# A change to a kernel

A Trainium2 kernel in Tile. Each change is traced through the code before it is run; then its result is given, and at the end why.

## The inputs

The reference program's inputs, by name, type and shape:

~~~text
x: float32 [12500, 256]
src: int32 [212500]
dst: int32 [212500]
edge_weight: float32 [212500]
L0_gnn_W: float32 [256, 256]
L0_gnn_b: float32 [256]
L0_ffn_gate_w: float32 [256, 8]
L0_ffn_gate_b: float32 [8]
L0_ffn_w1: float32 [8, 256, 1024]
L0_ffn_b1: float32 [8, 1024]
L0_ffn_w2: float32 [8, 1024, 256]
L0_ffn_b2: float32 [8, 256]
~~~

## The kernel

This version passes the check below. Parts that the changes do not touch are left out, as marked.

~~~python
from contextlib import ExitStack
import concourse.bass as bass
import concourse.tile as tile
from concourse import mybir
from concourse.bass import ds, ts
from concourse.masks import make_identity
from concourse._compat import with_exitstack
F32 = mybir.dt.float32
I32 = mybir.dt.int32
U8 = mybir.dt.uint8
AF = mybir.ActivationFunctionType
ALU = mybir.AluOpType
AX = mybir.AxisListType
PSUM = bass.MemoryType.PSUM
DRAM = bass.MemoryType.DRAM
P = 128
N = 12500
D = 256
E = 8
F = 1024
C = 1954
NE = 212500
J = 8
NG = (NE + P * J - 1) // (P * J)
CH = 8
EPS = 1e-5
FLT_MAX = 3.4028234663852886e38
SKIP = 1 << 20
FULL = N // P
TAIL = N - FULL * P
NT = FULL + 1
CHUNKS = [(t, CH, P) for t in range(0, 88, CH)] + [(88, 5, P), (93, 4, P), (FULL, 1, TAIL)]
LCH = [(t, min(CH, FULL - t), P) for t in range(0, FULL, CH)] + [(FULL, 1, TAIL)]
RW = D + 4
PE_ = (C + P - 1) // P
NP_ = E * PE_
FILL = float(1 << 20)
SLOTS = [(2, n) for n in (0, 3, 4, 4, 4, 4, 4, 4, 4, 2)] + [(1, n) for n in (10, 4, 3)]
assert len(SLOTS) == len(CHUNKS) - 1
LEFT = 24
LEAD = 16
AHEAD = 8
LOADED = 20
PACE = {1: 2.3, 2: 3.0}
RB = 5
RAW = RB * len(LCH)
KT = (NE + P - 1) // P
G = 15
GE = G * P
GROUPS = [(k, min(G, KT - k)) for k in range(0, KT, G)]
NGR = len(GROUPS)
PER = NE // N
MARGIN = 768
def groups_of(t):
    return range(max(0, (P * PER * t - MARGIN) // GE),
                 min(NGR - 1, (P * PER * (t + 1) + MARGIN - 1) // GE) + 1)
SLOPE = GE / PER
LOW = -(MARGIN - 1) / PER
HIGH = (GE + MARGIN) / PER
# ... lines 60 to 64 left out
def gnn_moe_kernel(ctx: ExitStack, tc: tile.TileContext, x, src, dst, ew, wT, gb, gate_w, gate_b,
                   w1, b1, w2, b2, out):
    nc = tc.nc
    consts = ctx.enter_context(tc.tile_pool(name="consts", bufs=1))
    dram = ctx.enter_context(tc.tile_pool(name="dram", bufs=1, space=DRAM))
    feat = dram.tile([N, D], F32, name="feat")
    buf = dram.tile([(NP_ + 2) * P, RW], F32, name="buf")
    ident = consts.tile([P, P], F32, name="ident")
    make_identity(nc, ident)
    ones = consts.tile([P, P], F32, name="ones")
    nc.vector.memset(ones, 1.0)
    cols = consts.tile([P, P], F32, name="cols")
    nc.gpsimd.iota(cols, pattern=[[1, P]], base=0, channel_multiplier=0,
                   allow_small_or_imprecise_dtypes=True)
    pcol = consts.tile([P, 1], F32, name="pcol")
    nc.gpsimd.iota(pcol, pattern=[[1, 1]], base=0, channel_multiplier=1,
                   allow_small_or_imprecise_dtypes=True)
    tokc = consts.tile([P, NT], F32, name="tokc")
    nc.gpsimd.iota(tokc, pattern=[[P, NT]], base=0, channel_multiplier=1,
                   allow_small_or_imprecise_dtypes=True)
    upto = consts.tile([P, P], F32, name="upto")
    nc.vector.tensor_scalar(upto, cols, pcol, None, op0=ALU.is_ge)
    before = consts.tile([P, P], F32, name="before")
    nc.vector.tensor_scalar(before, cols, pcol, None, op0=ALU.is_lt)
    mine = consts.tile([P, E], F32, name="mine")
    lo = consts.tile([P, E], F32, name="lo")
    nc.vector.tensor_scalar(mine, cols[:, :E], float(PE_), pcol, op0=ALU.mult, op1=ALU.is_le)
    nc.vector.tensor_scalar(lo, cols[:, :E], 1.0, float(PE_), op0=ALU.add, op1=ALU.mult)
    nc.vector.tensor_scalar(lo, lo, pcol, None, op0=ALU.is_gt)
    nc.vector.tensor_mul(mine, mine, lo)
    page_of = consts.tile([P, 2], F32, name="page_of")
    page0 = consts.tile([P, 1], F32, name="page0")
    tmp8 = consts.tile([P, E], F32, name="tmp8")
    nc.vector.tensor_mul(tmp8, mine, cols[:, :E])
    nc.vector.tensor_reduce(page_of[:, 1:2], tmp8, axis=AX.X, op=ALU.add)
    nc.vector.tensor_scalar(page_of[:, 0:1], pcol, float(P), -float(NP_ * P), op0=ALU.mult,
                            op1=ALU.add)
    nc.vector.tensor_scalar(page0, page_of[:, 1:2], -float(PE_), pcol, op0=ALU.mult, op1=ALU.add)
    nc.vector.tensor_scalar(page0, page0, float(P), None, op0=ALU.mult)
    even = consts.tile([P, 1], F32, name="even")
    nc.vector.tensor_reduce(even, ident.rearrange("p (q a) -> p a q", a=2)[:, 0, :], axis=AX.X,
                            op=ALU.add)
    pair_of = consts.tile([P, 2], F32, name="pair_of")
    nc.vector.tensor_scalar(pair_of, page_of, even, None, op0=ALU.mult)
    need = consts.tile([P, 1], F32, name="need")
    nc.vector.tensor_scalar(need, even, float(P), float(P), op0=ALU.mult, op1=ALU.add)
    n_bad = consts.tile([1, 1], I32, name="n_bad")
    gb_sb = consts.tile([P, D], F32, name="gb_sb")
    wT_sb = consts.tile([P, 2, D], F32, name="wT_sb")
    gw_sb = consts.tile([P, 2, E], F32, name="gw_sb")
    gateb_sb = consts.tile([P, E], F32, name="gateb_sb")
    keep = ctx.enter_context(tc.tile_pool(name="keep", bufs=1))
    run = keep.tile([P, E], F32, name="run")
    posted = keep.tile([P, 1], F32, name="posted")
    place_of = keep.tile([P, 1], F32, name="place_of")
    listed = keep.tile([P, 1], F32, name="listed")
    taken = keep.tile([P, 1], F32, name="taken")
    left_i = keep.tile([1, 1], I32, name="left_i")
    def load_rows(t, src_rows, t0, nt, rows, eng):
        eng.dma_start(t[:rows, :nt, :],
                      src_rows[t0 * P:t0 * P + nt * rows, :].rearrange("(j p) d -> p j d", p=rows))
    def store_rows(dst_rows, t, t0, nt, rows, eng):
        return eng.dma_start(
            dst_rows[t0 * P:t0 * P + nt * rows, :].rearrange("(j p) d -> p j d", p=rows),
            t[:rows, :nt, :])
    def ln_new(pool, n=CH):
        return pool.tile([P, n, 6], F32, name="bn"), pool.tile([P, n, 2], F32, name="mv")
    def ln_stats(ln, x_, j, rows):
        nc.vector.bn_stats(ln[0][:rows, j, :], x_)
        nc.vector.bn_aggr(ln[1][:rows, j, :], ln[0][:rows, j, :])
    def ln_root(pool, v, n, rows):
        s = pool.tile([P, n], F32, name="sd")
        nc.scalar.activation(s[:rows, :], v[:rows, :], AF.Sqrt)
        return s
    def ln_inverse(pool, v, s, n, rows):
        r = pool.tile([P, n], F32, name="rs")
        nc.vector.reciprocal(r[:rows, :], s[:rows, :])
        q = pool.tile([P, n], F32, name="rq")
        nc.vector.tensor_mul(q[:rows, :], r[:rows, :], r[:rows, :])
        nc.vector.tensor_mul(q[:rows, :], q[:rows, :], v[:rows, :])
        nc.vector.tensor_scalar(q[:rows, :], q[:rows, :], -0.5, 1.5, op0=ALU.mult, op1=ALU.add)
        nc.vector.tensor_mul(r[:rows, :], r[:rows, :], q[:rows, :])
        return r
    def ln_scale(pool, ln, nt, rows):
        v = pool.tile([P, nt], F32, name="ve")
        nc.vector.tensor_scalar_add(v[:rows, :], ln[1][:rows, :nt, 1], EPS)
        yield
        s = ln_root(pool, v, nt, rows)
        yield
        return ln_inverse(pool, v, s, nt, rows)
    def through(g):
        while True:
            try:
                next(g)
            except StopIteration as e:
                return e.value
    def ln_apply(xn, x_, ln, r, j, rows):
        nc.vector.tensor_scalar(xn, x_, ln[1][:rows, j, 0:1], r[:rows, j:j + 1], op0=ALU.subtract,
                                op1=ALU.mult)
    class Ffn:
        def __init__(self, p3, p4, ps_m, ps_t, ps_h, ps_y):
            self.p3, self.p4 = p3, p4
            self.ps_m, self.ps_t, self.ps_h, self.ps_y = ps_m, ps_t, ps_h, ps_y
            self.puts, self.sends, self.loads = [], [], []
            self.paired = False
            self.before = None
            nc.vector.memset(run, 0.0)
            nc.vector.memset(posted, 0.0)
            nc.vector.memset(place_of, -1.0)
            nc.vector.memset(listed, 0.0)
            nc.vector.memset(taken, 0.0)
        def fill(self):
            fill = self.p3.tile([P, RW], F32, name="fill", bufs=1)
            nc.vector.memset(fill, FILL)
            v = buf.rearrange("(a p) d -> p a d", p=P)
            for a in range(0, NP_ + 2, 10):
                n = min(10, NP_ + 2 - a)
                nc.sync.dma_start(v[:, a:a + n, :], fill[:, None, :].to_broadcast([P, n, RW]))
                yield
        def psum(self, name):
            return self.ps_m.tile([P, 512], F32, name="ms")
        def route(self, rt, ln, t0, nt, rows):
            p3 = self.p3
            yield
            r = yield from ln_scale(p3, ln, nt, rows)
            o = store_rows(out, rt[:, :, :D], t0, nt, rows, nc.scalar)
            for i in self.sends:
                tc.declare_no_dep(o.ins, i.ins, reason="pages hold tokens of earlier chunks")
            lgs = p3.tile([P, CH, E], F32, name="lgs")
            xn = {}
            def normal(j):
                xn[j] = p3.tile([P, D], F32, name="xn1", bufs=3)
                ln_apply(xn[j][:rows, :], rt[:rows, j, :D], ln, r, j, rows)
# ... lines 198 to 203 left out
            for j in range(nt):
                if j + 2 < nt:
                    normal(j + 2)
                pt = self.ps_t.tile([P, 512], F32, name="pT")
# ... lines 208 to 210 left out
                xT = p3.tile([P, 2, P], F32, name="xT", bufs=3)
# ... lines 212 to 220 left out
            def small(name, last=E, dt=F32):
                t = p3.tile([P, CH, last], dt, name=name)
                return t[:rows, :nt, :]
            def along(t):
                return t.to_broadcast([rows, nt, E])
            def per_e(t):
                return t[:rows, None, :].to_broadcast([rows, nt, E])
# ... lines 228 to 269 left out
            def put(j):
                s = nc.gpsimd.indirect_dma_start(
                    out=buf[:, :], out_offset=bass.IndirectOffsetOnAxis(ap=to[:, j, :], axis=0),
                    in_=rt[:rows, j, :], in_offset=None, bounds_check=NP_ * P - 1, oob_is_err=False)
                for i in self.puts:
                    if i is not self.before:
                        tc.declare_no_dep(s.ins, i.ins, reason="each token has a row of its own")
                for i in self.loads:
                    tc.declare_no_dep(s.ins, i.ins, reason="pages that are read are full")
                self.puts.append(s)
                self.before = s
            self.put = [(put, j) for j in range(nt)]
        def split(self):
            back = self.p3.tile([P, 1], F32, name="back")
            nc.vector.tensor_tensor(back, place_of, taken, op=ALU.is_ge)
            nc.vector.tensor_sub(posted, posted, back)
            nc.vector.tensor_copy(listed, taken)
        def listing(self, of, n, count=False):
# ... lines 288 to 291 left out
            c8 = p3.tile([P, E], F32, name="c8")
            nc.vector.tensor_mul(c8, run, mine)
            c = p3.tile([P, 1], F32, name="c1")
            nc.vector.tensor_reduce(c, c8, axis=AX.X, op=ALU.add)
            nc.vector.tensor_scalar(c, c, float(C), page0, op0=ALU.min, op1=ALU.subtract)
            new = p3.tile([P, 1], F32, name="new")
# ... lines 298 to 301 left out
            if of == 2:
                one = p3.tile([P, 1], F32, name="one")
# ... lines 304 to 309 left out
            at = p3.tile([P, 1], F32, name="at")
# ... lines 311 to 314 left out
            oh = p3.tile([P, 32], F32, name="ohp")
# ... lines 316 to 324 left out
            li = p3.tile([1, 2, 32], I32, name="li", bufs=3)
# ... lines 326 to 331 left out
        def last(self):
            p3 = self.p3
            c8 = p3.tile([P, E], F32, name="c8")
            nc.vector.tensor_mul(c8, run, mine)
            c = p3.tile([P, 1], F32, name="c1")
            nc.vector.tensor_reduce(c, c8, axis=AX.X, op=ALU.add)
            nc.vector.tensor_scalar(c, c, float(C), page0, op0=ALU.min, op1=ALU.subtract)
            some = p3.tile([P, 1], F32, name="some")
# ... lines 340 to 344 left out
            lp = p3.tile([1, E], I32, name="lp", bufs=1)
            nc.vector.tensor_scalar(lp, pi[0:1, :E], float(NP_ * P), None, op0=ALU.add)
            return lp
        def load(self, of, li, i, e=None):
# ... lines 349 to 356 left out
            pg = p4.tile([P, 2, RW], F32, name="pg")
# ... lines 358 to 360 left out
        def weights(self, e):
            p4 = self.p4
            b1_sb = p4.tile([P, F // P], F32, name="b1_sb", bufs=3)
            nc.sync.dma_start(b1_sb, b1[:, ds(e, 1), :].rearrange("p a f -> p (a f)"))
            b2_sb = p4.tile([P, D], F32, name="b2_sb", bufs=3)
            nc.sync.dma_start(b2_sb, b2[ds(e, 1), :].rearrange("a d -> (a d)").partition_broadcast(P))
            w1_sb = p4.tile([P, 2, F], F32, name="w1_sb", bufs=3)
            nc.sync.dma_start(w1_sb, w1[ds(e, 1)].rearrange("a (k p) f -> p (a k) f", p=P))
            w2_sb = p4.tile([P, F // P, D], F32, name="w2_sb", bufs=3)
            nc.sync.dma_start(w2_sb, w2[ds(e, 1)].rearrange("a (f p) d -> p (a f) d", p=P))
            return w1_sb, w2_sb, b1_sb, b2_sb
        def fresh(self, of, pg):
            xg = self.p4.tile([P, 2, D], F32, name="xg")
            for a in range(of):
                nc.vector.tensor_scalar(xg[:, a, :], pg[:, a, :D], pg[:, a, D:D + 1],
                                        pg[:, a, D + 1:D + 2], op0=ALU.subtract, op1=ALU.mult)
            return xg
        def turn(self, of, xg):
            n = of * P
            pt = self.ps_t.tile([P, 512], F32, name="pT")
            for k in range(2):
                for a in range(of):
                    nc.tensor.transpose(pt[:, k * n + a * P:k * n + (a + 1) * P],
                                        xg[:, a, k * P:(k + 1) * P], ident)
            xT = self.p4.tile([P, 4 * P], F32, name="gT")
            nc.scalar.copy(xT[:, :2 * n], pt[:, :2 * n])
            return xT
        def products(self, of, pg, w1_sb, w2_sb, b1_sb, b2_sb, xT, between=None):
            p4, n = self.p4, of * P
            hT = p4.tile([P, F // P, 2 * P], F32, name="hT", bufs=1)
            per = 512 // n
            for f0 in range(0, F // P, per):
                ph = self.ps_h.tile([P, 512], F32, name="ph")
                for f in range(f0, f0 + per):
                    c = (f - f0) * n
                    for k in range(2):
                        nc.tensor.matmul(ph[:, c:c + n], w1_sb[:, k, f * P:(f + 1) * P],
                                         xT[:, k * n:(k + 1) * n], start=(k == 0), stop=(k == 1))
                for f in range(f0, f0 + per):
                    c = (f - f0) * n
                    nc.scalar.activation(hT[:, f, :n], ph[:, c:c + n], AF.Relu, bias=b1_sb[:, f:f + 1])
                yield 1
            if between:
                between()
            py = self.ps_y.tile([P, 2, D], F32, name="py")
            for a in range(of):
                for f in range(F // P):
                    nc.tensor.matmul(py[:, a, :], hT[:, f, a * P:(a + 1) * P], w2_sb[:, f, :],
                                     start=(f == 0), stop=(f == F // P - 1))
                    if f == 3 or f == 7 and a < of - 1:
                        yield 1
            self.out = self.finish(of, pg, py, b2_sb)
        def finish(self, of, pg, py, b2_sb):
            p4 = self.p4
            y = p4.tile([P, 2, D], F32, name="y", bufs=1)
# ... lines 416 to 418 left out
            for a in range(of):
                nc.scalar.activation(y[:, a, :], y[:, a, :], AF.Copy, scale=pg[:, a, D + 2:D + 3])
            yield 1
            fin = p4.tile([P, 2, D], U8, name="fin")
            nc.vector.tensor_scalar(fin[:, :of, :], yv, 0.0, 0.0, op0=ALU.mult, op1=ALU.is_equal)
            hi = p4.tile([P, 2, D], F32, name="hi", bufs=1)
            nc.vector.tensor_scalar(hi[:, :of, :], yv, FLT_MAX, 1e4, op0=ALU.is_gt, op1=ALU.mult)
            z = p4.tile([P, 2, D], F32, name="z")
            zv = z[:, :of, :]
            nc.vector.tensor_scalar(zv, yv, -FLT_MAX, -1e4, op0=ALU.is_lt, op1=ALU.mult)
            yield 1
            nc.vector.tensor_add(zv, zv, hi[:, :of, :])
            nc.vector.copy_predicated(zv, fin[:, :of, :], yv)
            nc.vector.tensor_add(zv, zv, pg[:, :of, :D])
            to = p4.tile([P, 2, 1], I32, name="tok")
            nc.vector.tensor_copy(to[:, :of, :], pg[:, :of, D + 3:RW])
            def send(a):
                s = nc.gpsimd.indirect_dma_start(
                    out=out[:, :], out_offset=bass.IndirectOffsetOnAxis(ap=to[:, a, :], axis=0),
                    in_=z[:, a, :], in_offset=None, bounds_check=N - 1, oob_is_err=False)
                for o in self.sends:
                    if o is not self.before:
                        tc.declare_no_dep(s.ins, o.ins, reason="each token is in one page")
                self.sends.append(s)
                self.before = s
# ... lines 444 to 448 left out
        def page(self, of, li, i):
            got = self.load(of, li, i)
            through(self.products(*got, self.turn(got[0], self.fresh(*got[:2]))))
            through(self.out)
# ... lines 453 to 463 left out
                def between():
                    if e + 1 < E:
                        turned[e + 1] = self.turn(1, news[e + 1])
# ... lines 467 to 480 left out
    with tc.tile_pool(name="edges", bufs=1) as edges:
        src_i = edges.tile([P, NG * J], I32, name="src_i")
        w_sb = edges.tile([P, NG * J], F32, name="w_sb")
        rel = edges.tile([P, NG * J], F32, name="rel")
        win = edges.tile([P, NGR], F32, name="win")
        with tc.tile_pool(name="p2", bufs=32) as p2, tc.tile_pool(name="p2h", bufs=12) as p2h, \
                tc.tile_pool(name="p2o", bufs=2) as p2o, tc.tile_pool(name="p3", bufs=2) as p3, \
                tc.tile_pool(name="p4", bufs=2) as p4, tc.tile_pool(
                    name="ps_e", bufs=2, space=PSUM) as ps_e, tc.tile_pool(
                        name="ps_m", bufs=2, space=PSUM) as ps_m, tc.tile_pool(
                            name="ps_t", bufs=1, space=PSUM) as ps_t, tc.tile_pool(
                                name="ps_h", bufs=2, space=PSUM) as ps_h, tc.tile_pool(
                                    name="ps_y", bufs=1, space=PSUM) as ps_y, tc.manual_schedule():
            ffn = Ffn(p3, p4, ps_m, ps_t, ps_h, ps_y)
            sums, ms, hs = {}, {}, {}
            pool_q, pages = [], []
            def gather(k):
                m = p2.tile([P, D], F32, name="m")
                nc.gpsimd.indirect_dma_start(
                    out=m, out_offset=None, in_=x[:, :] if k < RAW else feat[:, :],
                    in_offset=bass.IndirectOffsetOnAxis(ap=src_i[:, k:k + 1], axis=0))
                ffn.before = None
                ms[k] = m
            def onehot(k):
                h = p2h.tile([P, P], F32, name="h")
                nc.vector.tensor_scalar(h, cols, rel[:, k:k + 1], w_sb[:, k:k + 1], op0=ALU.is_equal,
                                        op1=ALU.mult)
                hs[k] = h
            def product(k):
                j = k % G
                if j == 0:
                    product.pw = ps_e.tile([P, D], F32, name="pw")
                last = j == GROUPS[k // G][1] - 1
                nc.tensor.matmul(product.pw, hs.pop(k), ms.pop(k), start=(j == 0), stop=last)
                if last:
                    ws = p2o.tile([P, D], F32, name="ws", bufs=6)
                    nc.scalar.copy(ws, product.pw)
                    sums[k // G] = ws
            def nodes():
                xs, shifts = [], {}
                def shift(t):
                    for g in groups_of(t) if t < NT else ():
                        s = p2o.tile([P, P], F32, name="s", bufs=8)
                        nc.vector.tensor_scalar(s, cols, float(P * t), win[:, g:g + 1], op0=ALU.add,
                                                op1=ALU.is_equal)
                        shifts[t, g] = s
                for c, (t0, nt, rows) in enumerate(CHUNKS):
                    rt = p3.tile([P, CH, RW], F32, name="rt")
                    ln = ln_new(p3)
                    for t in range(t0, t0 + nt):
                        for i in range(len(xs), min(t + 3, NT)):
                            x_ = p3.tile([P, D], F32, name="xt", bufs=4)
                            r = min(P, N - i * P)
                            nc.scalar.dma_start(x_[:r, :], x[i * P:i * P + r, :])
                            xs.append(x_)
                        if t == 0:
                            shift(t)
                        gs = groups_of(t)
                        while gs[-1] not in sums:
                            yield
                        yield
                        pa = ffn.psum("pa")[:, :2 * P]
                        aT = p2o.tile([P, 2 * P], F32, name="aT")
                        for k in range(2):
                            for g in gs:
                                nc.tensor.matmul(pa[:, k * P:(k + 1) * P],
                                                 sums[g][:, k * P:(k + 1) * P], shifts[t, g],
                                                 start=(g == gs[0]), stop=(g == gs[-1]))
                            yield
                        nc.scalar.copy(aT, pa)
                        shift(t + 1)
                        yield
                        px = ffn.psum("px")[:, :D]
                        for k in range(2):
                            nc.tensor.matmul(px[:rows, :], aT[:, k * P:k * P + rows], wT_sb[:, k, :],
                                             start=(k == 0), stop=(k == 1))
                        x1 = rt[:rows, t - t0, :D]
                        nc.vector.tensor_add(x1, xs[t][:rows, :], px[:rows, :])
                        nc.vector.tensor_add(x1, x1, gb_sb[:rows, :])
                        ln_stats(ln, x1, t - t0, rows)
                    yield from ffn.route(rt, ln, t0, nt, rows)
                    pool_q.extend(ffn.put)
                    if c < len(CHUNKS) - 1 and SLOTS[c][1]:
                        yield from ffn.listing(*SLOTS[c])
                        li = ffn.li
                        while pool_q:
                            yield
                        of, n = SLOTS[c]
                        pages.extend((of, li, i) for i in range(n))
                        yield
            def experts(now):
                ready, work, at = [], None, 0.0
                while pages or ready or work:
                    if pages and len(ready) < 2:
                        ready.append([now[0], ffn.load(*pages.pop(0)), None])
                    if ready and not ready[0][2] and now[0] >= ready[0][0] + LOADED - 3:
                        ready[0][2] = ffn.fresh(*ready[0][1][:2])
                    if not work and ready and now[0] >= max(at, ready[0][0] + LOADED):
                        _, got, xg = ready.pop(0)
                        at = max(at, now[0]) + PACE[got[0]]
                        work = ffn.products(*got, ffn.turn(got[0], xg))
                    elif work and now[0] >= at:
                        at += PACE[got[0]]
                        if next(work, None) is None:
                            work = None
                            outs.append(ffn.out)
                    yield
            dst_i = p3.tile([P, NG * J], I32, name="dst_i", tag="rt")
            dst_f = p3.tile([P, NG * J], F32, name="dst_f", tag="rt")
            base = p3.tile([P, NGR], F32, name="base", bufs=1)
            def minus(t, of):
                a = KT // G * G
                nc.vector.tensor_sub(t[:, :a].rearrange("p (g j) -> p g j", j=G),
                                     dst_f[:, :a].rearrange("p (g j) -> p g j", j=G),
                                     of[:, :KT // G, None].to_broadcast([P, KT // G, G]))
                if a < KT:
                    nc.vector.tensor_sub(t[:, a:KT], dst_f[:, a:KT],
                                         of[:, KT // G:KT // G + 1].to_broadcast([P, KT - a]))
            def places():
                nc.vector.tensor_copy(dst_f, dst_i)
                pb = ffn.psum("pb")[:, :NGR]
                nc.tensor.matmul(pb, ones[0:1, :], dst_f[0:1, 0:KT:G], start=True, stop=True)
                nc.scalar.copy(base, pb)
                minus(rel, base)
                nc.vector.tensor_scalar(win, base, pcol, None, op0=ALU.add)
            def check():
                line = p3.tile([P, NGR], F32, name="line", bufs=1)
                nc.vector.tensor_scalar(line, cols[:, :NGR], SLOPE, None, op0=ALU.mult)
                off = p4.tile([P, NG * J], F32, name="off", tag="w1_sb", bufs=3)
                minus(off, line)
                yield
                good = p4.tile([P, NG * J], F32, name="good", tag="w2_sb", bufs=3)
                gv, rv, ov = good[:, :KT], rel[:, :KT], off[:, :KT]
                nc.vector.tensor_scalar(gv, rv, 0.0, None, op0=ALU.is_ge)
                yield
                for v, a, op in ((rv, float(P - 1), ALU.is_le), (ov, LOW + 0.05, ALU.is_ge),
                                 (ov, HIGH - 0.05, ALU.is_le)):
                    nc.vector.scalar_tensor_tensor(gv, v, a, gv, op0=op, op1=ALU.mult)
                    yield
                cnt = p3.tile([P, 1], F32, name="cnt", bufs=1)
                nc.vector.tensor_reduce(cnt, gv, axis=AX.X, op=ALU.add)
                yield
                pc = ffn.psum("pc")[0:1, 0:1]
                nc.tensor.matmul(pc, ones[:, 0:1], cnt, start=True, stop=True)
                nc.vector.tensor_scalar(n_bad, pc, -1.0, float(P * KT), op0=ALU.mult, op1=ALU.add)
            B = CH + RB
            def table():
                nc.sync.dma_start(src_i, src.rearrange("p g j -> p (g j)"))
                xts, lns, vs, ss, batch, sq = {}, {}, {}, {}, {}, {}
                n = len(LCH)
                for i in range(n + 3):
                    if i < n:
                        t0, nt, rows = LCH[i]
                        xts[i] = p4.tile([P, CH, D], F32, name="xt", tag="w1_sb", bufs=3)
                        load_rows(xts[i], x, t0, nt, rows, nc.sync)
                        for k in range(i * RB, (i + 1) * RB):
                            gather(k)
                    if i == 0:
                        nc.sync.dma_start(dst_i, dst.rearrange("p g j -> p (g j)"))
                        nc.sync.dma_start(w_sb, ew.rearrange("p g j -> p (g j)"))
                    lns[i] = ln_new(p3, B)
                    mv = lns[i][1]
                    if 0 <= i - 1 < n:
                        batch[i - 1] = p3.tile([P, 2, RB], F32, name="sums", bufs=3)
                        for j in range(RB):
                            junk = p3.tile([P, D], F32, name="junk", bufs=1)
                            nc.scalar.activation(junk, ms[(i - 1) * RB + j], AF.Identity,
                                                 accum_out=batch[i - 1][:, 0, j:j + 1])
                    if 0 <= i - 2 < n:
                        sq[i - 2] = p3.tile([P, RB], F32, name="squares")
                        for j in range(RB):
                            junk = p3.tile([P, D], F32, name="junk", bufs=1)
                            nc.scalar.activation(junk, ms[(i - 2) * RB + j], AF.Square,
                                                 bias=batch[i - 2][:, 1, j:j + 1],
                                                 accum_out=sq[i - 2][:, j:j + 1])
                    if i >= 1:
                        r = ln_inverse(p3, vs[i - 1], ss[i - 1], B, P)
                        nb = p3.tile([P, B], F32, name="nb")
                        nc.vector.scalar_tensor_tensor(nb, lns[i - 1][1][:, :, 0], -1.0, r,
                                                       op0=ALU.mult, op1=ALU.mult)
                    if 0 <= i - 1 < n:
                        t0, nt, rows = LCH[i - 1]
                        xt = xts.pop(i - 1)
                        xn = p4.tile([P, CH, D], F32, name="xn", tag="w2_sb", bufs=3)
                        for j in range(nt):
                            if j % 4 == 3:
                                ln_apply(xn[:rows, j, :], xt[:rows, j, :], lns[i - 1], r, j, rows)
                            else:
                                nc.scalar.activation(xn[:rows, j, :], xt[:rows, j, :], AF.Identity,
                                                     bias=nb[:rows, j:j + 1], scale=r[:rows, j:j + 1])
                        store_rows(feat, xn, t0, nt, rows, nc.scalar)
                    if 0 <= i - 3 < n:
                        for j in range(RB):
                            m = ms[(i - 3) * RB + j]
                            nc.scalar.activation(m, m, AF.Identity, bias=nb[:, CH + j:CH + j + 1],
                                                 scale=r[:, CH + j:CH + j + 1])
                    if i == 1:
                        places()
                    nt = 0
                    if i < n:
                        t0, nt, rows = LCH[i]
                        if nt < CH or rows < P:
                            nc.vector.memset(mv[:, :CH, :], 1.0)
                        for j in range(nt):
                            ln_stats(lns[i], xts[i][:rows, j, :], j, rows)
                    else:
                        nc.vector.memset(mv[:, :CH, :], 1.0)
                    if 0 <= i - 1 < n:
                        nc.vector.tensor_scalar(batch[i - 1][:, 1, :], batch[i - 1][:, 0, :], -1.0 / D,
                                                None, op0=ALU.mult)
                    if 0 <= i - 2 < n:
                        nc.vector.tensor_scalar(mv[:, CH:, 0], batch[i - 2][:, 1, :], -1.0, None,
                                                op0=ALU.mult)
                        nc.vector.tensor_scalar(mv[:, CH:, 1], sq[i - 2], 1.0 / D, None, op0=ALU.mult)
                    else:
                        nc.vector.memset(mv[:, CH:, :], 1.0)
                    vs[i] = p3.tile([P, B], F32, name="ve")
                    nc.vector.tensor_scalar_add(vs[i], mv[:, :, 1], EPS)
                    ss[i] = ln_root(p3, vs[i], B, P)
                    if i >= 4:
                        for k in range((i - 4) * RB, (i - 3) * RB):
                            onehot(k)
                            product(k)
                nc.sync.dma_start(wT_sb, wT.rearrange("(k p) o -> p k o", p=P))
                nc.sync.dma_start(gb_sb, gb.partition_broadcast(P))
                nc.sync.dma_start(gw_sb, gate_w.rearrange("(k p) e -> p k e", p=P))
                nc.sync.dma_start(gateb_sb, gate_b.partition_broadcast(P))
                return (n - 1) * RB
            done = table()
            made = done
            now, outs = [RAW], []
            a, b = nodes(), None
            extra = [ffn.fill(), check()]
            alive = True
            while alive or pages or b or outs:
                s = now[0]
                if s < KT:
                    gather(s)
                if pool_q:
                    f, j = pool_q.pop(0)
                    f(j)
                else:
                    for o in outs[:1]:
                        if next(o, None) is None:
                            outs.remove(o)
                while made < min(KT, max(done, s - LEAD) + AHEAD):
                    onehot(made)
                    made += 1
                if done < KT and done <= s - LEAD:
# ... lines 730 to 733 left out
                if alive:
                    alive = next(a, 0) is None
                if pages and not b:
                    b = experts(now)
                if b and next(b, 0) == 0:
                    b = None
                now[0] += 1
            for f, j in pool_q:
                f(j)
            ffn.rest()
    some = nc.values_load(n_bad[0:1, 0:1], min_val=0, max_val=P * KT,
                          skip_runtime_bounds_check_because="a count of edges")
    with tc.If(some > 0):
        acc = dram.tile([N + P, D], F32, name="acc")
        with tc.tile_pool(name="p2z", bufs=1) as pz:
            zeros = pz.tile([P, D], F32, name="zeros")
            nc.vector.memset(zeros, 0.0)
            nc.sync.dma_start(acc[:NT * P, :].rearrange("(j p) d -> p j d", p=P),
                              zeros[:, None, :].to_broadcast([P, NT, D]))
            nc.sync.dma_start(acc[N:, :], zeros)
        with tc.tile_pool(name="p2s", bufs=2) as q, tc.tile_pool(
                name="ps2s", bufs=2, space=PSUM) as qs:
            spare = q.tile([P, 1], F32, name="spare", bufs=1)
            nc.vector.tensor_scalar_add(spare, pcol, float(N))
            with tc.For_i(0, NG, 1) as g:
                s8 = q.tile([P, J], I32, name="s8")
                nc.sync.dma_start(s8, src[:, ds(g, 1), :].rearrange("p a j -> p (a j)"))
                d8i = q.tile([P, J], I32, name="d8i")
                nc.sync.dma_start(d8i, dst[:, ds(g, 1), :].rearrange("p a j -> p (a j)"))
                w8 = q.tile([P, J], F32, name="w8")
                nc.sync.dma_start(w8, ew[:, ds(g, 1), :].rearrange("p a j -> p (a j)"))
                d8 = q.tile([P, J], F32, name="d8")
                nc.vector.tensor_copy(d8, d8i)
                for j in range(J):
                    m = q.tile([P, D], F32, name="sm", bufs=3)
# ... lines 769 to 771 left out
                    mw = q.tile([P, D], F32, name="smw")
                    nc.vector.tensor_scalar_mul(mw, m, w8[:, j:j + 1])
                    d = d8[:, j:j + 1]
                    pd = qs.tile([P, P], F32, name="pd")
                    nc.tensor.transpose(pd, d.to_broadcast([P, P]), ident)
                    same = q.tile([P, P], F32, name="same")
                    nc.vector.tensor_scalar(same, pd, d, None, op0=ALU.is_equal)
                    pm = qs.tile([P, D], F32, name="pm")
                    nc.tensor.matmul(pm, same, mw, start=True, stop=True)
                    sm = q.tile([P, D], F32, name="ssum")
                    nc.scalar.copy(sm, pm)
                    scr = q.tile([P, P], F32, name="scr")
                    dup = q.tile([P, 1], F32, name="dup")
                    nc.vector.scalar_tensor_tensor(scr, same, 1.0, before, op0=ALU.mult,
                                                   op1=ALU.mult, accum_out=dup)
                    nc.vector.tensor_scalar(dup, dup, 0.0, None, op0=ALU.is_gt)
                    away = q.tile([P, 1], F32, name="away")
                    nc.vector.tensor_sub(away, spare, d)
                    nc.vector.tensor_mul(away, away, dup)
                    idx = q.tile([P, 1], I32, name="sidx")
                    nc.vector.tensor_add(idx, away, d)
                    nc.gpsimd.indirect_dma_start(
                        out=acc[:, :], out_offset=bass.IndirectOffsetOnAxis(ap=idx[:, :1], axis=0),
                        in_=sm, in_offset=None, compute_op=ALU.add)
        with tc.tile_pool(name="q3", bufs=2) as p3, tc.tile_pool(name="q4", bufs=2) as p4, \
                tc.tile_pool(name="qs_m", bufs=2, space=PSUM) as ps_m, tc.tile_pool(
                    name="qs_t", bufs=1, space=PSUM) as ps_t, tc.tile_pool(
                        name="qs_h", bufs=2, space=PSUM) as ps_h, tc.tile_pool(
                            name="qs_y", bufs=1, space=PSUM) as ps_y:
            ffn = Ffn(p3, p4, ps_m, ps_t, ps_h, ps_y)
            through(ffn.fill())
            for c, (t0, nt, rows) in enumerate(CHUNKS):
                rt = p3.tile([P, CH, RW], F32, name="rt")
                xt = p3.tile([P, CH, D], F32, name="xt")
                load_rows(xt, x, t0, nt, rows, nc.sync)
                at = p3.tile([P, CH, D], F32, name="at8")
                load_rows(at, acc, t0, nt, rows, nc.sync)
                ln = ln_new(p3)
                for j in range(nt):
                    pt = ps_t.tile([P, 512], F32, name="pT")
                    for k in range(2):
                        nc.tensor.transpose(pt[:, k * P:k * P + rows],
                                            at[:rows, j, k * P:(k + 1) * P], ident[:rows, :rows])
                    aT = p3.tile([P, 2, P], F32, name="qT")
                    nc.scalar.copy(aT[:, :, :rows],
                                   pt[:, :2 * P].rearrange("p (k r) -> p k r", k=2)[:, :, :rows])
                    px = ffn.psum("px")[:, :D]
                    for k in range(2):
                        nc.tensor.matmul(px[:rows, :], aT[:, k, :rows], wT_sb[:, k, :],
                                         start=(k == 0), stop=(k == 1))
                    x1 = rt[:rows, j, :D]
                    nc.vector.tensor_add(x1, xt[:rows, j, :], px[:rows, :])
                    nc.vector.tensor_add(x1, x1, gb_sb[:rows, :])
                    ln_stats(ln, x1, j, rows)
                through(ffn.route(rt, ln, t0, nt, rows))
                for f, j in ffn.put:
                    f(j)
                if c < len(CHUNKS) - 1 and SLOTS[c][1]:
                    through(ffn.listing(*SLOTS[c]))
                    for i in range(SLOTS[c][1]):
                        ffn.page(SLOTS[c][0], ffn.li, i)
            ffn.rest()
def kernel(x, src, dst, edge_weight, L0_gnn_W, L0_gnn_b, L0_ffn_gate_w, L0_ffn_gate_b,
           L0_ffn_w1, L0_ffn_b1, L0_ffn_w2, L0_ffn_b2):
# ... lines 836 to 838 left out
    def by_group(a, mode):
        a = np.pad(np.asarray(a), (0, NG * J * P - NE), mode=mode)
        return np.ascontiguousarray(a.reshape(NG, J, P).transpose(2, 0, 1))
    ins = {
        "x": x,
        "src": by_group(src, "constant"),
        "dst": by_group(dst, "edge"),
        "ew": by_group(edge_weight, "constant"),
        "wT": np.asarray(L0_gnn_W).T,
        "gb": L0_gnn_b,
        "gate_w": L0_ffn_gate_w,
# ... lines 850 to 857 left out
    for name, a in ins.items():
        a = np.ascontiguousarray(a)
        arrays[f"in_{name}"] = a
        args.append(nc.dram_tensor(f"in_{name}", a.shape, mybir.dt.from_np(a.dtype),
                                   kind="ExternalInput").ap())
    args.append(nc.dram_tensor("out_0", (N, D), F32, kind="ExternalOutput").ap())
# ... lines 864 to 868 left out
~~~

## The check

Each version is built for the chip and then run in the instruction-level simulator with its race detector on. The run must end, and the outputs must be finite and agree with the reference within bounds. A version can fail by a data race, a semaphore race, a deadlock, NaN or inf, wrong values, a read of memory that it has not written, or a refusal by the build. The simulator fills memory that was never written with NaN and refuses most reads of bytes that still belong to an earlier tile. Tile gives a tile its slot at its first write; tiles of one tag take their slots in the order in which the code first writes them, while other ready work may be reordered; a deadlock over slots is found when the kernel is built.

## Change 1, to the kernel above

~~~diff
--- before.py
+++ after.py
@@ -42,7 +42,8 @@
 AHEAD = 8
 LOADED = 20
 PACE = {1: 2.3, 2: 3.0}
-RB = 5
+RB = 8
+RS = 4
 RAW = RB * len(LCH)
 KT = (NE + P - 1) // P
 G = 15
@@ -501,10 +502,10 @@
                     in_offset=bass.IndirectOffsetOnAxis(ap=src_i[:, k:k + 1], axis=0))
                 ffn.before = None
                 ms[k] = m
-            def onehot(k):
+            def onehot(k, w=None):
                 h = p2h.tile([P, P], F32, name="h")
-                nc.vector.tensor_scalar(h, cols, rel[:, k:k + 1], w_sb[:, k:k + 1], op0=ALU.is_equal,
-                                        op1=ALU.mult)
+                nc.vector.tensor_scalar(h, cols, rel[:, k:k + 1], w_sb[:, k:k + 1] if w is None else w,
+                                        op0=ALU.is_equal, op1=ALU.mult)
                 hs[k] = h
             def product(k):
                 j = k % G
@@ -603,6 +604,13 @@
                 nc.scalar.copy(base, pb)
                 minus(rel, base)
                 nc.vector.tensor_scalar(win, base, pcol, None, op0=ALU.add)
+            def center():
+                pm = ffn.psum("pm")[:, :D]
+                for k in range(2):
+                    nc.tensor.matmul(pm, ones, wT_sb[:, k, :], start=(k == 0), stop=(k == 1))
+                for k in range(2):
+                    nc.vector.scalar_tensor_tensor(wT_sb[:, k, :], pm, -1.0 / D, wT_sb[:, k, :],
+                                                   op0=ALU.mult, op1=ALU.add)
             def check():
                 line = p3.tile([P, NGR], F32, name="line", bufs=1)
                 nc.vector.tensor_scalar(line, cols[:, :NGR], SLOPE, None, op0=ALU.mult)
@@ -626,9 +634,9 @@
             B = CH + RB
             def table():
                 nc.sync.dma_start(src_i, src.rearrange("p g j -> p (g j)"))
-                xts, lns, vs, ss, batch, sq = {}, {}, {}, {}, {}, {}
+                xts, mvs, vs, ss = {}, {}, {}, {}
                 n = len(LCH)
-                for i in range(n + 3):
+                for i in range(n + 2):
                     if i < n:
                         t0, nt, rows = LCH[i]
                         xts[i] = p4.tile([P, CH, D], F32, name="xt", tag="w1_sb", bufs=3)
@@ -638,74 +646,59 @@
                     if i == 0:
                         nc.sync.dma_start(dst_i, dst.rearrange("p g j -> p (g j)"))
                         nc.sync.dma_start(w_sb, ew.rearrange("p g j -> p (g j)"))
-                    lns[i] = ln_new(p3, B)
-                    mv = lns[i][1]
-                    if 0 <= i - 1 < n:
-                        batch[i - 1] = p3.tile([P, 2, RB], F32, name="sums", bufs=3)
-                        for j in range(RB):
-                            junk = p3.tile([P, D], F32, name="junk", bufs=1)
-                            nc.scalar.activation(junk, ms[(i - 1) * RB + j], AF.Identity,
-                                                 accum_out=batch[i - 1][:, 0, j:j + 1])
-                    if 0 <= i - 2 < n:
-                        sq[i - 2] = p3.tile([P, RB], F32, name="squares")
-                        for j in range(RB):
-                            junk = p3.tile([P, D], F32, name="junk", bufs=1)
-                            nc.scalar.activation(junk, ms[(i - 2) * RB + j], AF.Square,
-                                                 bias=batch[i - 2][:, 1, j:j + 1],
-                                                 accum_out=sq[i - 2][:, j:j + 1])
+                        nc.sync.dma_start(wT_sb, wT.rearrange("(k p) o -> p k o", p=P))
+                    ln = ln_new(p3, B)
+                    mvs[i] = mv = ln[1]
+                    raw = range((i - 1) * RB, i * RB) if 0 <= i - 1 < n else ()
+                    for j, k in enumerate(raw[:RS]):
+                        junk = p3.tile([P, D], F32, name="junk", bufs=1)
+                        nc.scalar.activation(junk, ms[k], AF.Identity, scale=-D ** -1.5,
+                                             accum_out=mv[:, CH + j, 0:1])
+                        junk = p3.tile([P, D], F32, name="junk", bufs=1)
+                        nc.scalar.activation(junk, ms[k], AF.Square, scale=D ** -0.5,
+                                             bias=mv[:, CH + j, 0:1],
+                                             accum_out=mv[:, CH + j, 1:2])
                     if i >= 1:
                         r = ln_inverse(p3, vs[i - 1], ss[i - 1], B, P)
-                        nb = p3.tile([P, B], F32, name="nb")
-                        nc.vector.scalar_tensor_tensor(nb, lns[i - 1][1][:, :, 0], -1.0, r,
+                        nb = p3.tile([P, CH], F32, name="nb")
+                        nc.vector.scalar_tensor_tensor(nb, mvs[i - 1][:, :CH, 0], -1.0, r[:, :CH],
                                                        op0=ALU.mult, op1=ALU.mult)
                     if 0 <= i - 1 < n:
                         t0, nt, rows = LCH[i - 1]
                         xt = xts.pop(i - 1)
                         xn = p4.tile([P, CH, D], F32, name="xn", tag="w2_sb", bufs=3)
                         for j in range(nt):
-                            if j % 4 == 3:
-                                ln_apply(xn[:rows, j, :], xt[:rows, j, :], lns[i - 1], r, j, rows)
-                            else:
-                                nc.scalar.activation(xn[:rows, j, :], xt[:rows, j, :], AF.Identity,
-                                                     bias=nb[:rows, j:j + 1], scale=r[:rows, j:j + 1])
+                            nc.scalar.activation(xn[:rows, j, :], xt[:rows, j, :], AF.Identity,
+                                                 bias=nb[:rows, j:j + 1], scale=r[:rows, j:j + 1])
                         store_rows(feat, xn, t0, nt, rows, nc.scalar)
-                    if 0 <= i - 3 < n:
-                        for j in range(RB):
-                            m = ms[(i - 3) * RB + j]
-                            nc.scalar.activation(m, m, AF.Identity, bias=nb[:, CH + j:CH + j + 1],
-                                                 scale=r[:, CH + j:CH + j + 1])
                     if i == 1:
                         places()
+                        center()
                     nt = 0
                     if i < n:
                         t0, nt, rows = LCH[i]
-                        if nt < CH or rows < P:
-                            nc.vector.memset(mv[:, :CH, :], 1.0)
-                        for j in range(nt):
-                            ln_stats(lns[i], xts[i][:rows, j, :], j, rows)
-                    else:
+                    if nt < CH or rows < P:
                         nc.vector.memset(mv[:, :CH, :], 1.0)
-                    if 0 <= i - 1 < n:
-                        nc.vector.tensor_scalar(batch[i - 1][:, 1, :], batch[i - 1][:, 0, :], -1.0 / D,
-                                                None, op0=ALU.mult)
-                    if 0 <= i - 2 < n:
-                        nc.vector.tensor_scalar(mv[:, CH:, 0], batch[i - 2][:, 1, :], -1.0, None,
-                                                op0=ALU.mult)
-                        nc.vector.tensor_scalar(mv[:, CH:, 1], sq[i - 2], 1.0 / D, None, op0=ALU.mult)
-                    else:
+                    for j in range(nt):
+                        ln_stats(ln, xts[i][:rows, j, :], j, rows)
+                    if not raw:
                         nc.vector.memset(mv[:, CH:, :], 1.0)
+                    for j, k in enumerate(raw[RS:]):
+                        ln_stats(ln, ms[k], CH + RS + j, P)
                     vs[i] = p3.tile([P, B], F32, name="ve")
                     nc.vector.tensor_scalar_add(vs[i], mv[:, :, 1], EPS)
                     ss[i] = ln_root(p3, vs[i], B, P)
-                    if i >= 4:
-                        for k in range((i - 4) * RB, (i - 3) * RB):
-                            onehot(k)
+                    if i >= 2:
+                        k0 = (i - 2) * RB
+                        wr = p3.tile([P, RB], F32, name="wr")
+                        nc.vector.tensor_mul(wr, w_sb[:, k0:k0 + RB], r[:, CH:])
+                        for k in range(k0, k0 + RB):
+                            onehot(k, wr[:, k - k0:k - k0 + 1])
                             product(k)
-                nc.sync.dma_start(wT_sb, wT.rearrange("(k p) o -> p k o", p=P))
                 nc.sync.dma_start(gb_sb, gb.partition_broadcast(P))
                 nc.sync.dma_start(gw_sb, gate_w.rearrange("(k p) e -> p k e", p=P))
                 nc.sync.dma_start(gateb_sb, gate_b.partition_broadcast(P))
-                return (n - 1) * RB
+                return n * RB
             done = table()
             made = done
             now, outs = [RAW], []
~~~

### Trace

1. The diff, hunk by hunk.
 - Constants: `RB` goes 5 to 8, `RS = 4` is new. `RAW` and `B` follow.
 - `onehot(k, w=None)`: the second scalar may be a given [P, 1] operand. Tag "h", 12 slots.
 - `center()`: one "ms" PSUM tile [P, 256] from `ones` and `wT_sb`, then `wT_sb` is rewritten in place.
 - `table()`: trip count n + 2 instead of n + 3; `wT_sb` loads at i == 0; `sums` and `squares` go; ACT accumulates into `mv` columns; `nb` shrinks to [P, CH]; every normalization of `xn` moves to ACT; the in-place normalization of raw messages goes; tag "wr" is new; products run for `(i - 2) * RB`; the return value is `n * RB`.

2. Constants. FULL = 97, TAIL = 84. LCH has 13 entries (t0 = 0, 8, ..., 96) plus the tail, so n = 14. RAW = 14 * 8 = 112, B = 16, KT = 1661. `range(n + 2)` gives i = 0..15.

3. Do the "m" tiles fit 32 slots? Trip i gathers 8i..8i+7. Products at trip i consume 8(i-2)..8(i-2)+7. At i = 2 the gathers 16..23 are added to 0..15, so 24 are live, then 8 go. At i = 13 the live ones are 88..111. At i = 15 the last eight, 104..111, are consumed. The maximum is 24, so `bufs=32` holds.

4. Which statistics does `wr` use? At trip i, `raw = range((i - 1) * RB, i * RB)` fills `mv[:, CH:]`, and `vs[i]` and `ss[i]` come from it. At trip i+1, `r` comes from `vs[i]`, and `k0 = (i + 1 - 2) * RB = (i - 1) * RB`, the same rows. For i = 2, k0 = 0 and r is from trip 1, raw 0..7. For i = 15, k0 = 104 and r is from trip 14, raw 104..111. The indices agree.

5. Arithmetic of the ACT statistics. Identity with scale -D**-1.5 accumulates -sum/D^1.5, which is -mean/sqrt(D). Square with scale D**-0.5 and that bias sums (x - mean)^2 / D, the variance. Column 0 of these entries has another meaning than a mean, but `nb` reads only `:CH`. The read of the accumulator as the next ACT bias is on the same engine; the Trainium skill warns that queue order does not make this safe, but Tile tracks the read-after-write and makes its semaphore.

6. Are all `mv` elements written before `tensor_scalar_add(vs[i], mv[:, :, 1], EPS)`? For i = 0, nt = 8 fills 0..7 and `if not raw` writes 8..15. For i = 7, stats fill 0..7, ACT fills 8..11 and `raw[RS:]` fills 12..15. For i = 12, nt = 1 and the memset comes first. For i = 13, rows = 84, nt = 1, memset first. For i = 14, nt = 0, memset plus raw 104..111. For i = 15 both memsets run. No byte is missing.

7. Is dropping the mean from raw messages valid? A gathered row now contributes w·r·x instead of w·r·(x - mean). `center()` computes `ones`ᵀ times `wT_sb` over both k halves, the sum over the 256 input features, and subtracts sum/D from each entry. A per-row constant then contributes zero through the product. Rows from `feat` already have zero mean, so the fallback, which uses the same `wT_sb`, is unharmed too.

8. `center()` operands. `ones` is memset in full; `wT_sb` is loaded at i == 0 and read at i == 1 under a tracked dependency. The output is 256 fp32 columns, half a bank. Vector takes one PSUM and one SBUF tensor, which is legal. Both in-place updates read `pm`, complete after stop. The "ms" slots (2) go to `pb` and then `pm`, both read at once.

9. Small slots. "mv" has two: `mvs[i]` is written while `mvs[i - 1]` is still read, so two are live. "ve", "sd" and "rs" have two slots as well, and in `table()` a new one is written only after the last read of the previous one. "wr" is read in its own trip. "h" is made and used in pairs. `ws` remains: `p2o.tile([P, D], F32, name="ws", bufs=6)`.

10. How many `ws` tiles are written inside `table()`? Before the change the return was (14 - 1) * 5 = 65 products; groups of 15 end at k = 14, 29, 44, 59, so four tiles. Now there are 112 products. Groups end at k = 14, 29, 44, 59, 74, 89, 104: seven tiles. Trip 15 runs k = 104..111, so `product(104)` writes the seventh, for group 6.

11. Who releases the first `ws`? Its only readers are the `sums[g]` matmuls in `nodes()`. That generator is made after `done = table()` and first advanced in the main loop. groups_of(0) ends at (2176 + 767) // 1920 = 1, so it is {0, 1}. groups_of(1) starts at (2176 - 768) // 1920 = 0, so group 0 is read again for t = 1. groups_of(2) starts at 3584 // 1920 = 1. Slot 0 is therefore free only after the t = 1 matmuls.

12. Does a cycle follow? Group 6's `nc.scalar.copy(ws, product.pw)` needs group 0's slot. The t = 1 matmuls that free it need a second `pa`. The "ms" tag has two slots, taken by `pa` and `px` of t = 0, and `pa` of t = 0 is freed by `nc.scalar.copy(aT, pa)`. That copy is on ACT, behind the `ws` copy in the written order. ScalarE's queue is strict FIFO, per the Trainium skill's TensorE page. So the ws copy waits for a matmul that waits for a later ACT instruction.

13. Could reordering undo this? If the scheduler moved the t = 0 and t = 1 node work ahead of the group 6 copy, the slot would come free; group 7's `pw` could use the PSUM slot of group 5 meanwhile. However, the region is under `tc.manual_schedule()`, and the whole loop paces the engines by its written order. With that order kept, the seventh `ws` has no slot at its first write, and everything that would free one is written after it.

14. The main loop otherwise: made = done = 112, now = 112, `max(112, 96) + 8 = 120`, so 8 one-hots in 12 slots; `gather` starts at 112. The "m" tiles reach about 17 live. Nothing else stops here.

15. Weighing. Statistics, centering and index shifts close by steps 4 to 8. The fault that remains is certain in the written order: seven `ws` tiles for six slots before any reader, found when slots are given out at build time. The only doubt is how much freedom the scheduler has under manual scheduling. The forecast is a deadlock over the "ws" slots.

Verdict before the run: it deadlocks (chance of passing: 10 in 100).

### Result

The version deadlocked.

~~~text
DeadlockException: Deadlock detected!
Tile ws_1909 (needed by I-1910, InstTensorCopy from kernel.py::518) is waiting for a slot of tag 'ws' (without tag= or offset=, a tile's tag is its name) of pool 'p2o' (bufs=6); all of that tag's slots are held by ws_1080, ws_1330, ws_1580, ws_1797, ws_580, ws_830.
Tile m_2310 (needed by I-2313, InstDMACopy from kernel.py::500) is waiting for a slot of tag 'm' (without tag= or offset=, a tile's tag is its name) of pool 'p2' (bufs=32); all of that tag's slots are held by m_1936, m_1977, m_1988, m_1996, m_2009, m_2024, m_2036, m_2047, m_2059, m_2073, m_2083, m_2091, m_2101, m_2115, m_2123, m_2129, m_2140, m_2154, m_2166, m_2176, m_2190, m_2206, m_2213, m_2220, m_2229, m_2242, m_2252, m_2266, m_2282, m_2289, m_2296, m_2303.
If the tiles on a line above must be live at the same time, raise bufs= for their tag or give some of them another tag.
  line 857, in kernel: with tile.TileContext(nc) as tc:
~~~

## Trying a fix

Steps 10 to 13 found it: `ws_1909`, wanted by I-1910, is group 6's tile, and the six holders are groups 0 to 5. The `m` line follows from those stalled products. Seven slots are needed; one of 32 `m` slots pays for the seventh, since step 3 needs 24.

~~~diff
--- before.py
+++ after.py
@@ -485,5 +485,5 @@
         rel = edges.tile([P, NG * J], F32, name="rel")
         win = edges.tile([P, NGR], F32, name="win")
-        with tc.tile_pool(name="p2", bufs=32) as p2, tc.tile_pool(name="p2h", bufs=12) as p2h, \
+        with tc.tile_pool(name="p2", bufs=31) as p2, tc.tile_pool(name="p2h", bufs=12) as p2h, \
                 tc.tile_pool(name="p2o", bufs=2) as p2o, tc.tile_pool(name="p3", bufs=2) as p3, \
                 tc.tile_pool(name="p4", bufs=2) as p4, tc.tile_pool(
@@ -515,5 +515,5 @@
                 nc.tensor.matmul(product.pw, hs.pop(k), ms.pop(k), start=(j == 0), stop=last)
                 if last:
-                    ws = p2o.tile([P, D], F32, name="ws", bufs=6)
+                    ws = p2o.tile([P, D], F32, name="ws", bufs=7)
                     nc.scalar.copy(ws, product.pw)
                     sums[k // G] = ws
~~~

`table()` ends with seven sums in seven slots. Group 7 ends at k = 119, written near s = 135, long after the t = 1 matmuls that free group 0. Both tiles are 1 KiB per partition, so the space total stays. `m` needs 24 slots in `table()` and about 17 later, under 31. What remains is a fault in the centering, statistics or left-out lines that the deadlock hid; the recount finds none. Chance of passing: 86 in 100.

The patched version passed the check.

The run confirms that seven `ws` and 31 `m` slots pass together; neither hunk was tested alone, and the patched version was not run on a chip. It cures the fault, and the only order it adds is the earlier reuse of an `m` slot. It gives up one slot of gather look-ahead. Its "near s = 135" and "about 17 later" rest on the left-out body under `if done < KT and done <= s - LEAD`. By the same count a smaller `RB` would also remove the shortage (7 gives 98 products and six sums in `table()`), at the cost of part of the change; that was not run.

## Why change 1 failed

A tile takes its slot at its first write, by the check's text; the slot comes free only after the tile's last use, for `ws` a read, which is how Tile releases tiles. So every group sum finished before `nodes()` is first advanced needs its own slot. Before the change `table()` made 65 products and four `ws` tiles; the next three came in the main loop, beside the node matmuls that free slots.

On a chip. The build stops while the instructions are being ordered, so no program exists and nothing reaches a chip.

The trace in hindsight. The forecast before the run was right. Steps 10 to 12 decided it and hold: seven group ends inside `table()`, six slots, and a release written behind the blocked copy. The result settles the doubt of steps 13 and 15: the scheduler did not bring the `t = 1` matmuls, which would have freed group 0's slot, ahead of I-1910. The full `m` tag is likely a knock-on; step 14's "about 17 live" was made for a loop that keeps moving. The patched version passed with 31 `m` slots, so the size of that tag was not a second fault.

To carry over. When a change moves more producing trips ahead of the first consumer under a manual schedule, count the tiles of each tag that are live at the same time before the last reader of its oldest tile is written, including tags the diff does not touch, and compare with `bufs`. Then find which engine must issue the release and whether it sits behind the blocked write.
